# A change to a kernel

A Trainium2 kernel in Tile for eight cores. Each change is traced through the code before it is run; then its result is given, and at the end why.

## The inputs

From the reference program:

~~~python
kernel_name = 'mk_vit_tower_postln_d1_tok_img256_r4_0890c2'
~~~

The reference program's inputs, by name, type and shape, before any split over the cores:

~~~text
x: bfloat16 [128, 64, 64, 64]
L0_tok_ln_q_w: bfloat16 [64]
L0_tok_ln_q_b: bfloat16 [64]
L0_tok_Wq: bfloat16 [64, 64]
L0_tok_ln_kv_w: bfloat16 [64]
L0_tok_ln_kv_b: bfloat16 [64]
L0_tok_Wkv: bfloat16 [128, 64]
L0_tok_proj_w: bfloat16 [64, 64]
L0_tok_proj_b: bfloat16 [64]
L0_attn_w_qkv: bfloat16 [64, 192]
L0_attn_w_proj: bfloat16 [64, 64]
L0_attn_b_proj: bfloat16 [64]
L0_attn_slopes: bfloat16 [8]
L0_ffn_router_w: bfloat16 [8, 64]
L0_ffn_w1: bfloat16 [8, 64, 64]
L0_ffn_b1: bfloat16 [8, 64]
L0_ffn_w2: bfloat16 [8, 64, 64]
L0_ffn_b2: bfloat16 [8, 64]
~~~

## The kernel

This version passes the check below. Lines that stand in the diff are not repeated here, as marked.

~~~python
import concourse.bass as bass
import concourse.tile as tile
from concourse import mybir
F32 = mybir.dt.float32
BF = mybir.dt.bfloat16
AF = mybir.ActivationFunctionType
OP = mybir.AluOpType
AX = mybir.AxisListType
NPAIR = 8
EPS = 1e-5
def input_shard_spec():
    return {"x": (("core_a", "core_b", "hbm"), None, None, None)}
def kernel(tc, ins, outs):
    nc = tc.nc
    V, S, G, T, SY = nc.vector, nc.scalar, nc.gpsimd, nc.tensor, nc.sync
    x = ins["x"]
    out = outs[0]
    from contextlib import ExitStack
    with ExitStack() as es:
        cst = es.enter_context(tc.tile_pool(name="cst", bufs=1))
        xp = es.enter_context(tc.tile_pool(name="xp", bufs=4))
# ... lines 22 to 35 stand in the diff
        G.memset(idf[:], 0.0)
        G.affine_select(out=idf[:], in_=idf[:], compare_op=OP.not_equal, fill=1.0, base=0,
                        pattern=[[-1, 128]], channel_multiplier=1)
        idb = C([128, 128], BF, "idb")
        V.tensor_copy(idb[:], idf[:])
        onesbd = C([128, 128], BF, "onesbd")
        G.memset(onesbd[:], 0.0)
        G.memset(onesbd[0:64, 0:64], 1.0 / 64)
        G.memset(onesbd[64:128, 64:128], 1.0 / 64)
        cbd = C([128, 128], F32, "cbd")
        V.tensor_sub(cbd[:], idf[:], onesbd[:])
        cbd_b = C([128, 128], BF, "cbd_b")
        V.tensor_copy(cbd_b[:], cbd[:])
        cbd2_b = C([128, 128], BF, "cbd2_b")
        V.tensor_scalar_mul(cbd2_b[:], cbd[:], 2.0)
        poolw = C([128, 128], BF, "poolw")
        V.tensor_scalar_mul(poolw[:], idf[:], 1.0 / 16)
        cdup = C([64, 128], F32, "cdup")
        V.tensor_copy(cdup[:, 0:64], cbd[0:64, 0:64])
        V.tensor_copy(cdup[:, 64:128], cbd[0:64, 0:64])
        hm16 = C([128, 16], F32, "hm16")
        G.memset(hm16[:], 1.0)
        G.affine_select(out=hm16[:], in_=hm16[:], compare_op=OP.is_ge, fill=0.0, base=0,
                        pattern=[[-8, 16]], channel_multiplier=1)
        G.affine_select(out=hm16[:], in_=hm16[:], compare_op=OP.is_ge, fill=0.0, base=7,
                        pattern=[[8, 16]], channel_multiplier=-1)
        hm8 = C([128, 8], F32, "hm8")
        V.tensor_add(hm8[:], hm16[:, 0:8], hm16[:, 8:16])
        hsw = C([128, 2, 32], BF, "hsw")
        G.memset(hsw[:], 0.0)
        stw = C([128, 2, 32], BF, "stw")
        G.memset(stw[:], 0.0)
        for hf in range(2):
            V.tensor_copy(hsw[:, hf, 16 * hf:16 * hf + 16], hm16[:])
            G.memset(stw[0:64, hf, 16 * hf:16 * hf + 8], 1.0 / 64)
            G.memset(stw[64:128, hf, 16 * hf + 8:16 * hf + 16], 1.0 / 64)
        hbd = C([128, 128], F32, "hbd")
        V.tensor_copy(hbd[:].rearrange("p (a d) -> p a d", d=8), hm16[:].unsqueeze(2).to_broadcast([128, 16, 8]))
        def load(ap, shape, name, eng=None):
            t = C(shape, BF, name)
            (eng or S).dma_start(out=t[:], in_=ap)
            return t
        names = ["L0_tok_ln_q_w", "L0_tok_ln_q_b", "L0_tok_ln_kv_w", "L0_tok_ln_kv_b", "L0_tok_proj_b", "L0_attn_b_proj"]
        vecs = C([128, 6], BF, "vecs")
        b1raw = C([128, 4], BF, "b1raw")
        with nc.allow_non_contiguous_dma(reason="tiny vectors"):
            for i, nm in enumerate(names):
                for d in range(2):
                    S.dma_start(out=vecs[64 * d:64 * d + 64, i:i + 1], in_=ins[nm].rearrange("(p o) -> p o", o=1))
            S.dma_start(out=b1raw[:], in_=ins["L0_ffn_b1"].rearrange("(a b) f -> (b f) a", b=2))
        vf = C([128, 6], F32, "vf")
        V.tensor_copy(vf[:], vecs[:])
        b1 = C([128, 4], F32, "b1")
        V.tensor_copy(b1[:], b1raw[:])
        lnqw, lnqb, lnkw, lnkb, projb, bproj = [vf[:, i:i + 1] for i in range(6)]
        wkv = load(ins["L0_tok_Wkv"][:, :], [128, 64], "wkv")
        wq = load(ins["L0_tok_Wq"][:, :], [64, 64], "wq")
        prj = load(ins["L0_tok_proj_w"][:, :], [64, 64], "prj")
        wqkv = load(ins["L0_attn_w_qkv"][:, :], [64, 192], "wqkv")
        wpj = load(ins["L0_attn_w_proj"][:, :], [64, 64], "wpj")
        rw = load(ins["L0_ffn_router_w"][:, :], [8, 64], "rw")
        w1r = C([128, 8, 64], BF, "w1r")
        for d in range(2):
            S.dma_start(out=w1r[64 * d:64 * d + 64, :, :], in_=ins["L0_ffn_w1"].rearrange("e c f -> c e f"))
        w2r = C([128, 4, 64], BF, "w2r")
        S.dma_start(out=w2r[:], in_=ins["L0_ffn_w2"].rearrange("(a b) f c -> (b f) a c", b=2))
        b2r = load(ins["L0_ffn_b2"][:, :], [8, 64], "b2r")
        slop = C([128, 8], BF, "slop")
        S.dma_start(out=slop[:], in_=ins["L0_attn_slopes"].rearrange("(o h) -> o h", o=1).to_broadcast([128, 8]))
        nsl = C([128, 8], F32, "nsl")
        V.tensor_scalar_mul(nsl[:], slop[:], -1.0)
        def transpose_sb(src, rows, cols, name, dup=1):
            p = psA.tile([128, 128], BF, name="a", tag="a")
            T.transpose(p[0:cols, 0:rows], src, idb[0:rows, 0:rows])
            t = C([cols, dup * rows], F32, name)
            for d in range(dup):
                V.tensor_copy(t[:, d * rows:(d + 1) * rows], p[0:cols, 0:rows])
            return t
        def blockdiag(dst, ps, c0):
            G.memset(dst, 0.0)
            V.tensor_copy(dst[0:64, 0:64], ps[0:64, c0:c0 + 64])
            V.tensor_copy(dst[64:128, 64:128], ps[64:128, c0:c0 + 64])
        wkvT = transpose_sb(wkv[:], 128, 64, "wkvT")
        wkvTs = C([64, 128], F32, "wkvTs")
        V.tensor_scalar_mul(wkvTs[:], wkvT[:], lnkw[0:64])
        p = pa()
        T.matmul(p[:, 0:128], lhsT=cdup[:], rhs=wkvTs[:], start=True, stop=True)
        wk_bd = C([128, 128], BF, "wk_bd")
        blockdiag(wk_bd[:], p, 0)
        wv_bd = C([128, 128], BF, "wv_bd")
        G.memset(wv_bd[:], 0.0)
        wvv = wv_bd[:].rearrange("p (d i h) -> p i h d", i=2, h=8)
        for d in range(2):
            V.tensor_copy(wvv[64 * d:64 * d + 64, d, :, :], p[64 * d:64 * d + 64, 64:128].rearrange("p (h d) -> p h d", d=8))
        wqT = transpose_sb(wq[:], 64, 64, "wqT", dup=2)
        wqTs = C([64, 64], F32, "wqTs")
        V.tensor_scalar(wqTs[:], wqT[:, 0:64], lnqw[0:64], 0.125, op0=OP.mult, op1=OP.mult)
        p = pa()
        T.matmul(p[:, 0:64], lhsT=cdup[:], rhs=wqTs[:], start=True, stop=True)
        wq_bd = C([128, 128], BF, "wq_bd")
        blockdiag(wq_bd[:], p, 0)
        p = pa()
        T.matmul(p[:, 0:1], lhsT=wqT[:], rhs=lnqb[0:64], start=True, stop=True)
        bq = C([128, 1], F32, "bq")
        V.tensor_scalar_mul(bq[:], p[:, 0:1], 0.125)
        prjT = transpose_sb(prj[:], 64, 64, "prjT", dup=2)
        perm = C([64, 128], F32, "perm")
        V.tensor_copy(perm[:].rearrange("p (d i h) -> p i h d", i=2, h=8),
                      idf[0:64, 0:64].rearrange("p (h d) -> p h d", d=8).unsqueeze(1).to_broadcast([64, 2, 8, 8]))
        imk = C([128, 2], F32, "imk")
        for d in range(2):
            V.tensor_reduce(out=imk[:, d:d + 1], in_=hm16[:].rearrange("p (a i) -> p i a", i=2)[:, d, :], axis=AX.X, op=OP.add)
        prj_bd = C([128, 128], BF, "prj_bd")
        p = pa()
        idup = C([64, 128], F32, "idup")
        V.tensor_copy(idup[:, 0:64], idf[0:64, 0:64])
        V.tensor_copy(idup[:, 64:128], idf[0:64, 0:64])
        T.matmul(p[:, 0:64], lhsT=perm[:], rhs=prjT[:, 0:64], start=True, stop=True)
        for d in range(2):
            V.tensor_scalar_mul(prj_bd[:, 64 * d:64 * d + 64], p[:, 0:64], imk[:, d:d + 1])
        p = pa()
        wvTd = C([64, 128], F32, "wvTd")
        V.tensor_copy(wvTd[:, 0:64], wkvT[:, 64:128])
        V.tensor_copy(wvTd[:, 64:128], wkvT[:, 64:128])
        T.matmul(p[:, 0:1], lhsT=wvTd[:], rhs=lnkb[0:64], start=True, stop=True)
        bv = C([128, 1], F32, "bv")
        V.tensor_copy(bv[:], p[:, 0:1])
        p = pa()
        T.matmul(p[:, 0:1], lhsT=prjT[:], rhs=bv[0:64], start=True, stop=True)
        cprj = C([128, 1], F32, "cprj")
        V.tensor_add(cprj[:], p[:, 0:1], projb)
        wf = C([64, 192], F32, "wf")
        V.tensor_copy(wf[:], wqkv[:])
        lq_bd = C([128, 128], BF, "lq_bd")
        lk_bd = C([128, 128], BF, "lk_bd")
        lkv_bd = C([128, 256], BF, "lkv_bd")
        p = pa()
        T.matmul(p[:, 0:192], lhsT=idup[:], rhs=wf[:], start=True, stop=True)
        blockdiag(lq_bd[:], p, 0)
        blockdiag(lk_bd[:], p, 64)
        V.tensor_copy(lkv_bd[:, 0:128], lk_bd[:])
        blockdiag(lkv_bd[:, 128:256], p, 128)
        lqh = C([128, 8, 128], BF, "lqh")
        hcol = C([128, 8, 128], BF, "hcol")
        G.memset(hcol[:], 1.0)
# ... lines 181 to 187 stand in the diff
        wpc = C([128, 64], F32, "wpc")
        V.tensor_copy(wpc[:], p[:, 0:64])
        wpc_bd = C([128, 128], BF, "wpc_bd")
# ... lines 191 to 203 stand in the diff
        G.iota(jm[64:128], pattern=[[0, 1]], base=0, channel_multiplier=1, allow_small_or_imprecise_dtypes=True)
        irow = C([128, 64], F32, "irow")
        G.iota(irow[:], pattern=[[1, 64]], base=0, channel_multiplier=0, allow_small_or_imprecise_dtypes=True)
        dif = C([128, 64], F32, "dif")
        V.tensor_scalar(dif[:], irow[:], jm[:], 0.0, op0=OP.subtract, op1=OP.max)
        lm = C([128, 8, 64], F32, "lm")
        for h in range(8):
            S.activation(lm[:, h, :], dif[:], AF.Exp, scale=nsl[:, h:h + 1])
        V.tensor_scalar_mul(lm[:], lm[:], SC)
        for d in range(2):
            G.affine_select(out=lm[64 * d:64 * d + 64], in_=lm[64 * d:64 * d + 64], compare_op=OP.is_ge, fill=0.0, base=0,
                            pattern=[[0, 8], [1, 64]], channel_multiplier=-1)
        nslp = C([128, 1], F32, "nslp")
        ntmp = C([128, 8], F32, "ntmp")
        V.tensor_mul(ntmp[:], nsl[:], hm8[:])
        V.tensor_reduce(out=nslp[:], in_=ntmp[:], axis=AX.X, op=OP.add)
        qdt = C([128, 64], F32, "qdt")
        S.activation(qdt[:], irow[:], AF.Exp, scale=nslp[:])
        V.tensor_scalar_mul(qdt[:], qdt[:], SC)
        icol = C([128, 4], F32, "icol")
        for k, b0 in enumerate((64, 128, 192, 64)):
            G.iota(icol[:, k:k + 1], pattern=[[0, 1]], base=b0, channel_multiplier=-1, allow_small_or_imprecise_dtypes=True)
        V.tensor_scalar_max(icol[:], icol[:], 0.0)
        kdt = C([128, 4, 8], F32, "kdt")
        for k in range(4):
            S.activation(kdt[:, k, :], nsl[:], AF.Exp, scale=icol[:, k:k + 1])
        G.memset(kdt[64:128, 0, :], 0.0)
        G.memset(kdt[64:128, 3, :], 0.0)
        kdf = C([128, 4, 16, 8], F32, "kdf")
        for d in range(2):
            V.tensor_copy(kdf[:, :, 8 * d:8 * d + 8, :], kdt[:].unsqueeze(3).to_broadcast([128, 4, 8, 8]))
        w1p = C([128, 2, 4, 128], BF, "w1p")
        G.memset(w1p[:], 0.0)
        for d in range(2):
            V.tensor_copy(w1p[64 * d:64 * d + 64, d, :, :], w1r[64 * d:64 * d + 64].rearrange("p (a b) f -> p a (b f)", b=2))
        w2c = C([128, 4, 64], BF, "w2c")
        for a in range(4):
            p = psA.tile([128, 128], BF, name="a", tag="a")
            T.transpose(p[0:64, :], w2r[:, a, :], idb[:])
            w2T = C([64, 128], F32, "w2T%d" % a)
            V.tensor_copy(w2T[:], p[0:64, :])
            p2 = pa()
            T.matmul(p2[:, 0:64], lhsT=w2T[:], rhs=cdup[:, 0:64], start=True, stop=True)
            V.tensor_copy(w2c[:, a, :], p2[:, 0:64])
        rwT = transpose_sb(rw[:], 8, 64, "rwT")
        p = pa()
        T.matmul(p[:, 0:8], lhsT=idup[:], rhs=rwT[:], start=True, stop=True)
        rw_bd = C([128, 16], BF, "rw_bd")
        G.memset(rw_bd[:], 0.0)
        V.tensor_copy(rw_bd[0:64, 0:8], p[0:64, 0:8])
        V.tensor_copy(rw_bd[64:128, 8:16], p[64:128, 0:8])
        b2T = transpose_sb(b2r[:], 8, 64, "b2T")
        b2Td = C([64, 2, 16], F32, "b2Td")
        V.memset(b2Td[:], 0.0)
        V.tensor_copy(b2Td[:, 0, 0:8], b2T[:])
        V.tensor_copy(b2Td[:, 1, 8:16], b2T[:])
        b2c = C([16, 2, 64], BF, "b2c")
        for d in range(2):
            p = pa()
            T.matmul(p[0:16, 0:64], lhsT=b2Td[:, d, :], rhs=cdup[:, 0:64], start=True, stop=True)
            V.tensor_copy(b2c[:, d, :], p[0:16, 0:64])
# ... lines 265 to 304 stand in the diff
            qrs = wk.tile([128, 256], F32, name="qrs", bufs=1)
            rsqrt(qrs[:], qvp[:, 0:256], qrs[:])
            qn = wk.tile([128, 256], F32, name="qn", bufs=1)
# ... lines 308 to 355 stand in the diff
            G.tensor_mul(aw[:], er[:], rs[:].unsqueeze(1).to_broadcast([128, 16, 32]))
            awd = dr.tile([128, 512], BF, name="awd")
# ... lines 358 to 376 stand in the diff
            hf = wk.tile([128, 256], F32, name="hf", bufs=1)
            V.tensor_add(hf[:], h_ps[:, 0:256], pool_f[:])
            hhi = wk.tile([128, 256], BF, name="hhi")
# ... lines 380 to 386 stand in the diff
            lk = wk.tile([128, 256], BF, name="lk")
# ... lines 388 to 394 stand in the diff
            vtk = wk.tile([128, 2, 128], BF, name="vtk")
            S.copy(vtk[:], kv_ps[:].rearrange("p (c k) -> p c k", c=2)[:, :, 128:256])
            kdc = wk.tile([128, 4, 128], BF, name="kdc")
# ... lines 398 to 438 stand in the diff
                                 rhs=qbd[r0:r0 + 64, :, b0:b0 + 64], start=True, stop=True)
                    pm = ch.tile([128, 8, 64], BF, name="pm")
# ... lines 441 to 474 stand in the diff
            lg = wk.tile([128, 8, 8], F32, name="lg")
            V.tensor_copy(lg[:].rearrange("p a b -> p (a b)"), lg_ps[:, 0:64])
            m8 = wk.tile([128, 8, 8], F32, name="m8")
            for a in range(8):
                V.max(out=m8[:, a, :], in_=lg[:, a, :])
            sel = wk.tile([128, 8, 8], F32, name="sel")
# ... lines 481 to 487 stand in the diff
            V.tensor_reduce(out=z[:], in_=le[:], axis=AX.X, op=OP.add)
            lt = wk.tile([128, 8, 8], F32, name="lt")
            V.tensor_mul(lt[:], le[:], sel[:])
            den = wk.tile([128, 8], F32, name="den")
            V.tensor_reduce(out=den[:], in_=lt[:], axis=AX.X, op=OP.add)
            V.scalar_tensor_tensor(den[:], in0=z[:], scalar=1e-12, in1=den[:], op0=OP.mult, op1=OP.max)
            V.reciprocal(den[:], den[:])
# ... lines 495 to 584 stand in the diff
~~~

## The check

Each version is built for the chip and then run in the instruction-level simulator with its race detector on. The run must end, and the outputs must be finite and agree with the reference within bounds. A version can fail by a data race, a semaphore race, a deadlock, NaN or inf, wrong values, a read of memory that it has not written, or a refusal by the build. The simulator fills memory that was never written with NaN and refuses most reads of bytes that still belong to an earlier tile. Tile gives a tile its slot at its first write; tiles of one tag take their slots in the order in which the code first writes them, while other ready work may be reordered; a deadlock over slots is found when the kernel is built.

## Change 1, to the kernel above

~~~diff
--- before.py
+++ after.py
@@ -22,14 +22,16 @@
         wk = es.enter_context(tc.tile_pool(name="wk", bufs=2))
         ch = es.enter_context(tc.tile_pool(name="ch", bufs=4))
         dr = es.enter_context(tc.tile_pool(name="dr", bufs=2, space=bass.MemoryType.DRAM))
-        psA = es.enter_context(tc.tile_pool(name="psA", bufs=3, space=bass.MemoryType.PSUM))
-        psB = es.enter_context(tc.tile_pool(name="psB", bufs=2, space=bass.MemoryType.PSUM))
-        psH = es.enter_context(tc.tile_pool(name="psH", bufs=1, space=bass.MemoryType.PSUM))
+        psA = es.enter_context(tc.tile_pool(name="psA", bufs=2, space=bass.MemoryType.PSUM))
+        psD = es.enter_context(tc.tile_pool(name="psD", bufs=2, space=bass.MemoryType.PSUM))
+        psS = es.enter_context(tc.tile_pool(name="psS", bufs=1, space=bass.MemoryType.PSUM))
+        psL = es.enter_context(tc.tile_pool(name="psL", bufs=1, space=bass.MemoryType.PSUM))
         psY = es.enter_context(tc.tile_pool(name="psY", bufs=1, space=bass.MemoryType.PSUM))
+        psO = es.enter_context(tc.tile_pool(name="psO", bufs=1, space=bass.MemoryType.PSUM))
         def pa(name="a", dt=F32, n=512):
             return psA.tile([128, n], dt, name=name, tag="a")
-        def pb(name="b"):
-            return psB.tile([128, 512], F32, name=name, tag="b")
+        def pd(name="d"):
+            return psD.tile([128, 512], F32, name=name, tag="d")
         def C(shape, dt, name):
             return cst.tile(shape, dt, name=name)
         idf = C([128, 128], F32, "idf")
@@ -181,7 +183,6 @@
         for pat, bs, in (([[-1, 8], [0, 2], [1, 8], [0, 8]], 0),):
             G.affine_select(out=hcol[:], in_=hcol[:], compare_op=OP.is_equal, fill=0.0, base=bs, pattern=pat, channel_multiplier=0)
         V.tensor_mul(lqh[:], lq_bd[:].unsqueeze(1).to_broadcast([128, 8, 128]), hcol[:])
-        wvT = transpose_sb(wqkv[:, 128:192], 64, 64, "lwvT", dup=2)
         wpjT = transpose_sb(wpj[:], 64, 64, "wpjT", dup=2)
         p = pa()
         T.matmul(p[:, 0:64], lhsT=wpjT[:], rhs=cdup[:, 0:64], start=True, stop=True)
@@ -191,13 +192,6 @@
         G.memset(wpc_bd[:], 0.0)
         for d in range(2):
             V.tensor_copy(wpc_bd[64 * d:64 * d + 64, 64 * d:64 * d + 64], wpc[64 * d:64 * d + 64, :])
-        wpm = C([64, 8, 64], F32, "wpm")
-        for h in range(8):
-            V.tensor_scalar_mul(wpm[:, h, :], wpc[0:64, :], hm8[0:64, h:h + 1])
-        p = pa()
-        T.matmul(p[:], lhsT=wvT[:], rhs=wpm[:].rearrange("p a b -> p (a b)"), start=True, stop=True)
-        mp = C([128, 512], BF, "mp")
-        V.tensor_copy(mp[:], p[:])
         SC = 8.0 ** -0.5
         jm = C([128, 1], F32, "jm")
         G.iota(jm[0:64], pattern=[[0, 1]], base=0, channel_multiplier=1, allow_small_or_imprecise_dtypes=True)
@@ -265,40 +259,69 @@
         epsc = C([128, 1], F32, "epsc")
         V.memset(epsc[:], EPS)
         LNEXP = "natural_log_exp_and_others"
-        xts, sqs, abcs, hps, h2s, cbs = {}, {}, {}, {}, {}, {}
+        st = {}
         def rsqrt(out_, in_, tmp, scale=1.0):
             S.activation(tmp, in_, AF.Ln, bias=epsc[:], scale=scale)
             S.activation(out_, tmp, AF.Exp, scale=-0.5)
         def XV(t):
             return t[:].rearrange("p (ph i pw j) -> p i j ph pw", ph=16, i=4, pw=16, j=4)
+        def load_x(pr):
+            xt = xp.tile([128, 4096], BF, name="xt", tag="xt")
+            sq = xp.tile([128, 4096], BF, name="sq", tag="sq", bufs=2)
+            src = x[2 * pr:2 * pr + 2].rearrange("b c h w -> (b c) (h w)")
+            np_ = 4 if pr == 0 else 1
+            for k in range(np_):
+                w = 4096 // np_
+                SY.dma_start(out=xt[:, w * k:w * k + w], in_=src[:, w * k:w * k + w])
+            st[pr] = dict(xt=xt, sq=sq)
         def gL(pr):
-            xt = xp.tile([128, 4096], BF, name="xt", tag="xt", bufs=3)
-            SY.dma_start(out=xt[:], in_=x[2 * pr:2 * pr + 2].rearrange("b c h w -> (b c) (h w)"))
-            sq = xp.tile([128, 4096], BF, name="sq", tag="sq", bufs=2)
-            xts[pr], sqs[pr] = xt, sq
+            yield 0.0
+            load_x(pr)
             for k in range(4):
+                yield 0.3 + 0.1 * k
                 sl = slice(1024 * k, 1024 * k + 1024)
-                G.tensor_mul(sq[:, sl], xt[:, sl], xt[:, sl])
-                yield
-        def chunkmm(dst, lhsT, src, j, first=True, last=True):
+                xt, sq = st[pr]["xt"], st[pr]["sq"]
+                (V if pr == 0 and k % 2 else G).tensor_mul(sq[:, sl], xt[:, sl], xt[:, sl])
+        def chunkmm(dst, lhsT, src, j):
             for i in range(4):
                 T.matmul(dst[:, i * 128:(i + 1) * 128], lhsT=lhsT, rhs=src[:, i, :, 2 * j:2 * j + 2, :],
-                         start=(first and i == 0), stop=(last and i == 3), skip_group_check=True)
-        def gA(pr):
-            xv, sv = XV(xts[pr]), XV(sqs[pr])
+                         start=(i == 0), stop=(i == 3), skip_group_check=True)
+        def gA1(pr):
+            yield 0.05
+            d = st[pr]
+            xv, sv = XV(d["xt"]), XV(d["sq"])
             pl = pa("pl")
             for n in range(16):
                 T.matmul(pl[:, 0:256], lhsT=poolw[:], rhs=xv[:, n // 4, n % 4, :, :], start=(n == 0), stop=(n == 15), skip_group_check=True)
-            pool_f = wk.tile([128, 256], F32, name="pool_f")
-            S.activation(pool_f[:], pl[:, 0:256], AF.Identity, bias=cprj[:])
             pool_b = wk.tile([128, 256], BF, name="pool_b")
             S.copy(pool_b[:], pl[:, 0:256])
-            hps[pr] = pool_f
-            yield
+            pool_f = wk.tile([128, 256], F32, name="pool_f", bufs=3)
+            S.activation(pool_f[:], pl[:, 0:256], AF.Identity, bias=cprj[:])
+            d["pool_f"] = pool_f
+            yield 0.15
             qst = pa("qst")
             T.matmul(qst[:, 0:256], lhsT=cbd_b[:], rhs=pool_b[:], start=True, stop=True)
             qsq = wk.tile([128, 256], BF, name="qsq")
             S.activation(qsq[:], qst[:, 0:256], AF.Square)
+            def stat(src, name):
+                dst = pa(name)
+                for hf in range(2):
+                    for i in range(4):
+                        for g in range(4):
+                            j = 4 * hf + g
+                            T.matmul(dst[32 * g:32 * g + 32, i * 128:(i + 1) * 128],
+                                     lhsT=stw[:, hf, :], rhs=src[:, i, :, 2 * j:2 * j + 2, :],
+                                     start=(hf == 0 and i == 0), stop=(hf == 1 and i == 3), skip_group_check=True)
+                return dst
+            yield 0.25
+            mean_ps = stat(xv, "mean")
+            msq = wk.tile([128, 512], F32, name="msq", bufs=1)
+            S.activation(msq[:], mean_ps[:], AF.Square)
+            yield 0.45
+            ex2_ps = stat(sv, "ex2")
+            var = wk.tile([128, 512], F32, name="var", bufs=1)
+            V.tensor_sub(var[:], ex2_ps[:], msq[:])
+            yield 0.66
             qvp = pa("qvp")
             T.matmul(qvp[:, 0:256], lhsT=onesbd[:], rhs=qsq[:], start=True, stop=True)
             T.matmul(qvp[:, 256:512], lhsT=wq_bd[:], rhs=pool_b[:], start=True, stop=True)
@@ -308,48 +331,39 @@
             V.tensor_mul(qn[:], qvp[:, 256:512], qrs[:])
             qb = wk.tile([128, 256], BF, name="qb")
             V.tensor_scalar_add(qb[:], qn[:], bq[:])
-            yield
-            mean_ps = pb("mean")
-            ex2_ps = pb("ex2")
-            for (dst, src, w) in ((mean_ps, xv, stw), (ex2_ps, sv, stw)):
-                for hf in range(2):
-                    for i in range(4):
-                        for g in range(4):
-                            j = 4 * hf + g
-                            T.matmul(dst[32 * g:32 * g + 32, i * 128:(i + 1) * 128],
-                                     lhsT=w[:, hf, :], rhs=src[:, i, :, 2 * j:2 * j + 2, :],
-                                     start=(hf == 0 and i == 0), stop=(hf == 1 and i == 3), skip_group_check=True)
-                yield
-            msq = wk.tile([128, 512], F32, name="msq", bufs=1)
-            S.activation(msq[:], mean_ps[:], AF.Square)
-            var = wk.tile([128, 512], F32, name="var")
-            V.tensor_sub(var[:], ex2_ps[:], msq[:])
+            d["qb"] = qb
+            yield 0.7
             rst = wk.tile([128, 512], F32, name="rst")
             rsqrt(rst[:], var[:], var[:])
-            yield
-            s_ps = pb("s")
+            d["rst"] = rst
+        def gA2(pr):
+            d = st[pr]
+            xv, qb, rst = XV(d["xt"]), d["qb"], d["rst"]
+            s_ps = psS.tile([128, 512], F32, name="s", tag="s")
             for j in range(8):
-                kp = pa("kp")
+                yield 0.02 + 0.05 * j
+                kp = pd("kp")
                 chunkmm(kp, wk_bd[:], xv, j)
                 pkq = ch.tile([128, 16, 32], BF, name="pkq")
                 V.tensor_mul(pkq[:], kp[:].rearrange("p (n q) -> p n q", n=16),
                              qb[:, 32 * j:32 * j + 32].unsqueeze(1).to_broadcast([128, 16, 32]))
                 T.matmul(s_ps[32 * (j % 4):32 * (j % 4) + 32, :], lhsT=hsw[:, j // 4, :],
                          rhs=pkq[:].rearrange("p n q -> p (n q)"), start=(j // 4 == 0), stop=(j // 4 == 1), skip_group_check=True)
-                yield
+            yield 0.45
             ss = wk.tile([128, 16, 32], BF, name="ss")
             V.tensor_mul(ss[:].rearrange("p n q -> p (n q)"), s_ps[:], rst[:])
             mx = wk.tile([128, 32], BF, name="mx")
             V.tensor_reduce(out=mx[:], in_=ss[:].rearrange("p n q -> p q n"), axis=AX.X, op=OP.max)
             sd = wk.tile([128, 16, 32], BF, name="sd")
             V.tensor_sub(sd[:], ss[:], mx[:].unsqueeze(1).to_broadcast([128, 16, 32]))
-            yield
+            yield 0.6
             ee = wk.tile([128, 16, 32], BF, name="ee")
             S.activation(ee[:], sd[:], AF.Exp)
-            sm = wk.tile([128, 32], F32, name="sm")
-            V.tensor_reduce(out=sm[:], in_=ee[:].rearrange("p n q -> p q n"), axis=AX.X, op=OP.add)
+            sm = pd("sm")
+            for n in range(16):
+                T.matmul(sm[:, 0:32], lhsT=idb[:], rhs=ee[:, n, :], start=(n == 0), stop=(n == 15), skip_group_check=True)
             rs = wk.tile([128, 32], F32, name="rs")
-            V.reciprocal(rs[:], sm[:])
+            V.reciprocal(rs[:], sm[:, 0:32])
             er = wk.tile([128, 16, 32], F32, name="er", bufs=1)
             G.tensor_mul(er[:].rearrange("p n q -> p (n q)"), ee[:].rearrange("p n q -> p (n q)"), rst[:])
             aw = wk.tile([128, 16, 32], BF, name="aw")
@@ -358,19 +372,20 @@
             SY.dma_start(out=awd[:], in_=aw[:].rearrange("p n q -> p (n q)"))
             abc = wk.tile([128, 8, 512], BF, name="abc")
             src = awd[:].rearrange("(a i) t -> i a t", i=16)
-            for d in range(8):
-                SY.dma_start(out=abc[16 * d:16 * d + 16, :, :], in_=src)
-            abcs[pr] = abc
-            yield
-        def gB(pr):
-            xv, abc, pool_f = XV(xts[pr]), abcs[pr], hps[pr]
-            h_ps = psH.tile([128, 512], F32, name="h", tag="h")
+            for k in range(8):
+                SY.dma_start(out=abc[16 * k:16 * k + 16, :, :], in_=src)
+            d["abc"] = abc
+        def gB1(pr):
+            d = st[pr]
+            xv, abc, pool_f = XV(d["xt"]), d["abc"], d["pool_f"]
             av = wk.tile([128, 8, 16, 32], BF, name="av", bufs=1)
             for j in range(8):
-                vp = pa("vp")
+                yield 0.04 + 0.05 * j
+                vp = pd("vp")
                 chunkmm(vp, wv_bd[:], xv, j)
                 V.tensor_mul(av[:, j, :, :].rearrange("p n q -> p (n q)"), vp[:], abc[:, (j % 4) * 2 + j // 4, :])
-                yield
+            yield 0.45
+            h_ps = pd("h")
             for n in range(16):
                 T.matmul(h_ps[:, 0:256].rearrange("p (j q) -> p j q", j=8), lhsT=prj_bd[:], rhs=av[:, :, n, :], start=(n == 0),
                          stop=(n == 15), skip_group_check=True)
@@ -380,7 +395,7 @@
             S.copy(hhi[:], hf[:])
             hlo = wk.tile([128, 256], BF, name="hlo")
             V.scalar_tensor_tensor(hlo[:], in0=hf[:], scalar=bproj, in1=hhi[:], op0=OP.add, op1=OP.subtract)
-            yield
+            yield 0.55
             qk_ps = pa("qk")
             T.matmul(qk_ps[:, 0:256], lhsT=lq_bd[:], rhs=hhi[:], start=True, stop=True)
             T.matmul(qk_ps[:, 256:512], lhsT=lk_bd[:], rhs=hhi[:], start=True, stop=True)
@@ -388,7 +403,7 @@
             S.copy(lk[:], qk_ps[:, 256:512])
             qdc = wk.tile([128, 3, 64], BF, name="qdc")
             V.tensor_mul(qdc[:], qk_ps[:, 64:256].rearrange("p (b i) -> p b i", b=3), qdt[:].unsqueeze(1).to_broadcast([128, 3, 64]))
-            yield
+            yield 0.6
             kv_ps = pa("kvp")
             for c in range(2):
                 T.matmul(kv_ps[:, 256 * c:256 * c + 256], lhsT=hhi[:, 128 * c:128 * c + 128], rhs=lkv_bd[:], start=True, stop=True)
@@ -398,41 +413,29 @@
             V.tensor_mul(kdc[:, 0:3, :], kv_ps[:, 0:128].unsqueeze(1).to_broadcast([128, 3, 128]),
                          kdf[:, 0:3].rearrange("p k a d -> p k (a d)"))
             V.tensor_mul(kdc[:, 3, :], kv_ps[:, 256:384], kdf[:, 3].rearrange("p a d -> p (a d)"))
-            yield
-            st_ps = pa("st")
+            qbd = wk.tile([128, 8, 256], BF, name="qbd")
+            for hg in range(4):
+                yield 0.62 + 0.06 * hg
+                qp = pa("qp")
+                for k in range(2):
+                    T.matmul(qp[:, 256 * k:256 * k + 256], lhsT=lqh[:, 2 * hg + k, :], rhs=hhi[:], start=True, stop=True)
+                S.copy(qbd[:, 2 * hg:2 * hg + 2, :].rearrange("p a b -> p (a b)"), qp[:])
+            yield 0.85
+            st_ps = pd("st")
             T.matmul(st_ps[:, 0:384], lhsT=vtk[:, 0, :], rhs=kdc[:, 0:3, :].rearrange("p a b -> p (a b)"), start=True, stop=False, skip_group_check=True)
             T.matmul(st_ps[:, 256:384], lhsT=vtk[:, 1, :], rhs=kdc[:, 3, :], start=False, stop=True, skip_group_check=True)
             stm = wk.tile([128, 3, 128], BF, name="stm")
             V.tensor_mul(stm[:], st_ps[:, 0:384].rearrange("p (b k) -> p b k", b=3), hbd[:].unsqueeze(1).to_broadcast([128, 3, 128]))
-            sp_ps = pa("sp")
-            for b in range(3):
-                T.matmul(sp_ps[:, 128 * b:128 * b + 128], lhsT=stm[:, b, :], rhs=wpc_bd[:], start=True, stop=True)
-            spb = wk.tile([128, 3, 128], BF, name="spb")
-            S.copy(spb[:].rearrange("p a b -> p (a b)"), sp_ps[:, 0:384])
-            yield
-            qbd = wk.tile([128, 8, 256], BF, name="qbd", bufs=1)
-            for hg in range(4):
-                qp = pa("qp")
-                for k in range(2):
-                    T.matmul(qp[:, 256 * k:256 * k + 256], lhsT=lqh[:, 2 * hg + k, :], rhs=hhi[:], start=True, stop=True)
-                S.copy(qbd[:, 2 * hg:2 * hg + 2, :].rearrange("p a b -> p (a b)"), qp[:])
-                yield
-            y = psY.tile([128, 2, 512], F32, name="y", tag="y")
-            for par in range(2):
-                for k, src in enumerate((hhi, hlo)):
-                    T.matmul(y[:, par, 0:128].rearrange("p (b i) -> p b i", b=2), lhsT=cbd_b[:],
-                             rhs=src[:].rearrange("p (b e i) -> p e b i", b=2, e=2)[:, par, :, :], start=(k == 0), stop=False, skip_group_check=True)
-            for b in range(1, 4):
-                T.matmul(y[:, b % 2, 64 * (b // 2):64 * (b // 2) + 64], lhsT=spb[:, b - 1, :], rhs=qdc[:, b - 1, :],
-                         start=False, stop=False, skip_group_check=True)
+            d.update(hhi=hhi, hlo=hlo, lk=lk, qdc=qdc, vtk=vtk, qbd=qbd, stm=stm)
+        def gB2(pr):
+            d = st[pr]
+            hhi, hlo, lk, qdc, vtk, qbd, stm = [d[k] for k in ("hhi", "hlo", "lk", "qdc", "vtk", "qbd", "stm")]
+            o_ps = psL.tile([128, 512], F32, name="lo", tag="lo")
             for c in range(2):
                 for im in range(2):
+                    yield 0.03 + 0.1 * (2 * c + im)
                     r0 = 64 * im
-                    vq_ps = pa("vq")
-                    T.matmul(vq_ps[:], lhsT=hhi[r0:r0 + 64, 128 * c:128 * c + 128], rhs=mp[r0:r0 + 64, :], start=True, stop=True)
-                    vq = ch.tile([128, 512], BF, name="vq")
-                    S.copy(vq[:], vq_ps[:])
-                    sc_ps = pa("sc")
+                    sc_ps = pd("sc")
                     for e in range(2):
                         b0 = 128 * c + 64 * e
                         T.matmul(sc_ps[64 * e:64 * e + 64, :], lhsT=lk[r0:r0 + 64, b0:b0 + 64],
@@ -441,34 +444,49 @@
                     V.tensor_mul(pm[:].rearrange("p a b -> p (a b)"), sc_ps[:], lm[:].rearrange("p a b -> p (a b)"))
                     for h in range(8):
                         for e in range(2):
-                            T.matmul(y[r0:r0 + 64, e, 64 * c:64 * c + 64], lhsT=vq[64 * e:64 * e + 64, 64 * h:64 * h + 64],
-                                     rhs=pm[64 * e:64 * e + 64, h, :], start=False, stop=(h == 7 and c == 1), skip_group_check=True)
-                    yield
-            yc = y[:, :, 0:128]
-            ysq = wk.tile([128, 2, 128], BF, name="ysq")
-            S.activation(ysq[:], yc, AF.Square)
+                            c0 = 128 * c + 64 * im + 8 * h
+                            T.matmul(o_ps[64 * e:64 * e + 64, c0:c0 + 8], lhsT=pm[64 * e:64 * e + 64, h, :],
+                                     rhs=vtk[64 * e:64 * e + 64, c, 64 * im + 8 * h:64 * im + 8 * h + 8],
+                                     start=True, stop=True, skip_group_check=True)
+            yield 0.42
+            ob = wk.tile([128, 2, 128], BF, name="ob")
+            S.copy(ob[:].rearrange("p a b -> p (a b)"), o_ps[:, 0:256])
+            oT = pa("oT")
+            for c in range(2):
+                T.matmul(oT[:, 128 * c:128 * c + 128], lhsT=ob[:, c, :], rhs=idb[:], start=(c == 0), stop=False, skip_group_check=True)
+            for b in range(1, 4):
+                T.matmul(oT[:, 64 * b:64 * b + 64], lhsT=stm[:, b - 1, :], rhs=qdc[:, b - 1, :],
+                         start=False, stop=(b == 3), skip_group_check=True)
+            oTb = wk.tile([128, 256], BF, name="oTb")
+            S.copy(oTb[:], oT[:, 0:256])
+            yield 0.5
+            y = psY.tile([128, 512], F32, name="y", tag="y")
+            for k, src in enumerate((hhi, hlo)):
+                T.matmul(y[:, 0:256], lhsT=cbd_b[:], rhs=src[:], start=(k == 0), stop=False, skip_group_check=True)
+            T.matmul(y[:, 0:256], lhsT=wpc_bd[:], rhs=oTb[:], start=False, stop=True, skip_group_check=True)
+            ysq = wk.tile([128, 256], BF, name="ysq")
+            S.activation(ysq[:], y[:, 0:256], AF.Square)
+            yield 0.72
             yv = pa("yv")
-            T.matmul(yv[:, 0:256], lhsT=onesbd[:], rhs=ysq[:].rearrange("p a b -> p (a b)"), start=True, stop=True)
-            yrs = wk.tile([128, 2, 128], F32, name="yrs")
-            rsqrt(yrs[:].rearrange("p a b -> p (a b)"), yv[:, 0:256], yrs[:].rearrange("p a b -> p (a b)"))
-            yield
-            h2 = wk.tile([128, 2, 2, 64], F32, name="h2", bufs=1)
-            V.tensor_mul(h2[:].rearrange("p b e i -> p e b i"), yc.rearrange("p e (b i) -> p e b i", b=2),
-                         yrs[:].rearrange("p e (b i) -> p e b i", b=2))
-            h2f = h2[:].rearrange("p b e i -> p (b e i)")
+            T.matmul(yv[:, 0:256], lhsT=onesbd[:], rhs=ysq[:], start=True, stop=True)
+            yrs = wk.tile([128, 256], F32, name="yrs")
+            rsqrt(yrs[:], yv[:, 0:256], yrs[:])
+            yield 0.78
+            h2 = wk.tile([128, 256], F32, name="h2", bufs=1)
+            V.tensor_mul(h2[:], y[:, 0:256], yrs[:])
             h2h = wk.tile([128, 256], BF, name="h2h", bufs=4)
-            S.copy(h2h[:], h2f)
+            S.copy(h2h[:], h2[:])
             h2l = wk.tile([128, 256], BF, name="h2l", bufs=4)
-            V.tensor_sub(h2l[:], h2f, h2h[:])
-            h2s[pr] = (h2h, h2l)
-            yield
+            V.tensor_sub(h2l[:], h2[:], h2h[:])
+            d["h2"] = (h2h, h2l)
         def TQ(t):
             return t[:].rearrange("p (q t) -> p t q", t=2)
         def gR(u):
-            lg_ps = pa("lg")
+            yield 0.0
+            lg_ps = pd("lg")
             for k2 in range(2):
                 for t in range(2):
-                    for k, src in enumerate(h2s[2 * u + k2]):
+                    for k, src in enumerate(st[2 * u + k2]["h2"]):
                         c0 = 32 * k2 + 16 * t
                         T.matmul(lg_ps[:, c0:c0 + 16], lhsT=TQ(src)[:, t, :], rhs=rw_bd[:],
                                  start=(c0 == 0 and k == 0), stop=(k2 == 1 and t == 1 and k == 1), skip_group_check=True)
@@ -481,7 +499,6 @@
             V.tensor_tensor(sel[:], lg[:], m8[:, :, 1:2].to_broadcast([128, 8, 8]), op=OP.is_ge)
             ld = wk.tile([128, 8, 8], F32, name="ld")
             V.tensor_sub(ld[:], lg[:], m8[:, :, 0:1].to_broadcast([128, 8, 8]))
-            yield
             le = wk.tile([128, 8, 8], F32, name="le")
             S.activation(le[:], ld[:], AF.Exp)
             z = wk.tile([128, 8], F32, name="z")
@@ -495,90 +512,93 @@
             cw = wk.tile([128, 8, 8], BF, name="cw")
             V.tensor_mul(cw[:], lt[:], den[:].unsqueeze(2).to_broadcast([128, 8, 8]))
             ct = wk.tile([16, 4, 128], BF, name="ct")
-            cp = psA.tile([128, 4, 128], BF, name="cp", tag="a")
+            cp = psD.tile([128, 4, 128], BF, name="cp", tag="d")
             for k in range(4):
                 T.transpose(cp[0:16, k, :], cw[:].rearrange("p (k i) e -> p k (i e)", k=4)[:, k, :], idb[:])
             V.tensor_copy(ct[:], cp[0:16])
             ctd = dr.tile([16, 512], BF, name="ctd")
             SY.dma_start(out=ctd[:], in_=ct[:].rearrange("p k q -> p (k q)"))
-            cb = wk.tile([128, 4, 2, 512], BF, name="cb", bufs=1)
+            cb = wk.tile([128, 4, 2, 512], BF, name="cb")
             srcv = ctd[:].rearrange("(i a b) n -> b a i n", i=2, a=4)
             for e2 in range(2):
                 for im in range(2):
                     SY.dma_start(out=cb[64 * e2:64 * e2 + 64, :, im, :], in_=srcv[e2, :, im, :].unsqueeze(0).to_broadcast([64, 4, 512]))
-            cbs[u] = (ct, cb)
-            yield
-        def gC(u):
-            ct, cb = cbs[u]
-            o = psY.tile([128, 2, 512], F32, name="o", tag="y")
-            for k2 in range(2):
-                h2h, h2l = h2s[2 * u + k2]
-                for t in range(2):
-                    ob = o[:, k2, 128 * t:128 * t + 128]
-                    for k, src in enumerate((h2h, h2l)):
-                        T.matmul(ob, lhsT=TQ(src)[:, t, :], rhs=cbd2_b[:], start=(t == 0 and k == 0), stop=False, skip_group_check=True)
-                    T.matmul(ob, lhsT=ct[:, 2 * k2 + t, :], rhs=b2c[:].rearrange("p a b -> p (a b)"), start=False, stop=False, skip_group_check=True)
+            st["c%d" % u] = (ct, cb, wk.tile([128, 4, 128], BF, name="mine"))
+        def gC(pr):
+            u, k2 = pr // 2, pr % 2
+            yield 0.14
+            ct, cb, mine = st["c%d" % u]
+            h2h, h2l = st[pr]["h2"]
             S.preload_act_table(AF.Gelu)
+            o = psO.tile([128, 512], F32, name="o", tag="o")
+            for t in range(2):
+                ob = o[:, 128 * t:128 * t + 128]
+                for k, src in enumerate((h2h, h2l)):
+                    T.matmul(ob, lhsT=TQ(src)[:, t, :], rhs=cbd2_b[:], start=(t == 0 and k == 0), stop=False, skip_group_check=True)
+                T.matmul(ob, lhsT=ct[:, 2 * k2 + t, :], rhs=b2c[:].rearrange("p a b -> p (a b)"), start=False, stop=False, skip_group_check=True)
             for a in range(4):
-                for k2 in range(2):
-                    h2h, h2l = h2s[2 * u + k2]
-                    hp = pa("hp")
-                    for im in range(2):
-                        T.matmul(hp[:, 256 * im:256 * im + 256], lhsT=w1p[:, im, a, :], rhs=TQ(h2h), start=True, stop=True)
-                    ge = ch.tile([128, 2, 256], BF, name="ge")
-                    S.activation(ge[:].rearrange("p a b -> p (a b)"), hp[:], AF.Gelu, bias=b1[:, a:a + 1])
-                    gc = ch.tile([128, 2, 2, 128], BF, name="gc")
-                    (V if u == 3 else G).tensor_mul(gc[:].rearrange("p i t q -> p i (t q)"), ge[:], cb[:, a, :, 256 * k2:256 * k2 + 256])
-                    for im in range(2):
-                        for t in range(2):
-                            T.matmul(o[:, k2, 128 * t + 64 * im:128 * t + 64 * im + 64], lhsT=gc[:, im, t, :], rhs=w2c[:, a, :],
-                                     start=False, stop=(a == 3), skip_group_check=True)
-                yield
+                yield 0.2 + 0.08 * a
+                hp = pa("hp")
+                for im in range(2):
+                    T.matmul(hp[:, 256 * im:256 * im + 256], lhsT=w1p[:, im, a, :], rhs=TQ(h2h), start=True, stop=True)
+                ge = ch.tile([128, 2, 256], BF, name="ge")
+                S.activation(ge[:].rearrange("p a b -> p (a b)"), hp[:], AF.Gelu, bias=b1[:, a:a + 1])
+                gc = ch.tile([128, 2, 2, 128], BF, name="gc")
+                (V if pr >= 6 else G).tensor_mul(gc[:].rearrange("p i t q -> p i (t q)"), ge[:], cb[:, a, :, 256 * k2:256 * k2 + 256])
+                for im in range(2):
+                    for t in range(2):
+                        T.matmul(o[:, 128 * t + 64 * im:128 * t + 64 * im + 64], lhsT=gc[:, im, t, :], rhs=w2c[:, a, :],
+                                 start=False, stop=(a == 3), skip_group_check=True)
+            yield 0.5
             S.preload_act_table_set(LNEXP)
-            osq = wk.tile([128, 2, 256], F32, name="osq", bufs=1)
-            S.activation(osq[:], o[:, :, 0:256], AF.Square)
-            ov = wk.tile([128, 8], F32, name="ov")
-            V.tensor_reduce(out=ov[:], in_=osq[:].rearrange("p k (g c) -> p (k g) c", c=64), axis=AX.X, op=OP.add)
+            yield 0.62
+            osq = wk.tile([128, 256], F32, name="osq", bufs=1)
+            S.activation(osq[:], o[:, 0:256], AF.Square)
+            ov = wk.tile([128, 4], F32, name="ov")
+            V.tensor_reduce(out=ov[:], in_=osq[:].rearrange("p (g c) -> p g c", c=64), axis=AX.X, op=OP.add)
+            yield 0.75
             rsqrt(ov[:], ov[:], ov[:], scale=1.0 / 64)
-            mine = wk.tile([128, 4, 128], BF, name="mine")
-            for k2 in range(2):
-                V.tensor_mul(mine[:, 2 * k2:2 * k2 + 2, :].rearrange("p i (t c) -> p t i c", t=2),
-                             o[:, k2, 0:256].rearrange("p (t i c) -> p t i c", t=2, i=2),
-                             ov[:, 4 * k2:4 * k2 + 4].rearrange("p (t i) -> p t i", t=2).unsqueeze(3).to_broadcast([128, 2, 2, 64]))
-            yield
-            every = wk.tile([128, 8, 4, 128], BF, name="every")
-            with tc.collective(replica_groups=[list(range(8))], shared_outs=[every[:]], sems=1) as cc:
-                (recv,) = cc.sems
-                cc.remote_dma_broadcast_einops(every[:].rearrange("p r a b -> p r (a b)"), mine[:].rearrange("p a b -> p (a b)"),
-                                               remote_sem=recv, repeat="R p f -> S p R f")
-                cc.wait_inc(recv, 16, acquire=[every[:]])
-            ovw = out.rearrange("(r s i) (p t) c -> s r p i (t c)", r=8, s=4, t=2)
-            for r in range(8):
-                (SY if r % 2 or u < 3 else S).dma_start(out=ovw[u, r], in_=every[:, r, :, :])
-            yield
-        def seq(*gs):
-            for g in gs:
-                yield from g
+            V.tensor_mul(mine[:, 2 * k2:2 * k2 + 2, :].rearrange("p i (t c) -> p t i c", t=2),
+                         o[:, 0:256].rearrange("p (t i c) -> p t i c", t=2, i=2),
+                         ov[:].rearrange("p (t i) -> p t i", t=2).unsqueeze(3).to_broadcast([128, 2, 2, 64]))
+            if k2 == 1:
+                yield 0.95
+                every = wk.tile([128, 8, 4, 128], BF, name="every")
+                with tc.collective(replica_groups=[list(range(8))], shared_outs=[every[:]], sems=1) as cc:
+                    (recv,) = cc.sems
+                    cc.remote_dma_broadcast_einops(every[:].rearrange("p r a b -> p r (a b)"), mine[:].rearrange("p a b -> p (a b)"),
+                                                   remote_sem=recv, repeat="R p f -> S p R f")
+                    cc.wait_inc(recv, 16, acquire=[every[:]])
+                ovw = out.rearrange("(r s i) (p t) c -> s r p i (t c)", r=8, s=4, t=2)
+                for r in range(8):
+                    (SY if r % 2 or u < 3 else S).dma_start(out=ovw[u, r], in_=every[:, r, :, :])
         def merge(*gs):
-            gs = list(gs)
-            while gs:
-                for g in list(gs):
-                    try:
-                        next(g)
-                    except StopIteration:
-                        gs.remove(g)
+            live = []
+            for k, g in enumerate(gs):
+                live.append([next(g), k, g])
+            while live:
+                e = min(live)
+                try:
+                    e[0] = next(e[2])
+                except StopIteration:
+                    live.remove(e)
         with tc.manual_schedule(engines={mybir.EngineType.Activation}):
             S.preload_act_table_set(LNEXP)
-            merge(gL(0))
-            for t in range(NPAIR + 1):
+            merge(gL(0), gA1(0))
+            for t in range(12):
                 gs = []
+                if t >= 4 and t % 2 == 0:
+                    gs.append(gR((t - 4) // 2))
+                if t + 1 < NPAIR:
+                    gs += [gL(t + 1)]
+                if 1 <= t and t - 1 < NPAIR:
+                    gs.append(gB1(t - 1))
+                if 2 <= t and t - 2 < NPAIR:
+                    gs.append(gB2(t - 2))
                 if t < NPAIR:
-                    gs.append(gA(t))
+                    gs.append(gA2(t))
+                if 4 <= t:
+                    gs.append(gC(t - 4))
                 if t + 1 < NPAIR:
-                    gs.append(gL(t + 1))
-                if t >= 1:
-                    gs.append(gB(t - 1))
-                if t >= 3 and t % 2 == 1:
-                    gs.append(seq(gR((t - 3) // 2), gC((t - 3) // 2)))
+                    gs += [gA1(t + 1)]
                 merge(*gs)
-            merge(seq(gR(3), gC(3)))
~~~

### Trace

1. Diff by hunk.
 - Pools: psA 3→2, psB and psH removed; psD(2), psS, psL, psO (1 each) added; psY kept. `pb` becomes `pd`, tag "d".
 - Constants `wvT`, `wpm`, `mp` removed.
 - `load_x`/`gL`: xt on the pool's 4 buffers, sq on 2; four square chunks, each after a numeric yield. `gA1` takes pooling, statistics, `qb`, `rst`.
 - `gA2`: scores in psS, `sm` now in PSUM through matmuls.
 - `gB1`: `h` in psD; qbd with 2 buffers; `stm` kept for later.
 - `gB2`: attention output in psL, then `oT`, `y` in one bank.
 - `gR`/`gC`: `lg`, `cp` in psD; `cb` with 2 buffers; `gC` per pair, `o` in psO; `mine` shared by two pairs.
 - `merge`: ordered by yielded number; the loop over t runs 12 times.

2. PSUM space. Every pool tile is at most [128, 512] F32, 2 KiB per partition, one bank. 2+2+1+1+1+1 = 8 banks, which is all that the Trainium skill's PSUM page gives. The old sum was 3+2+1+2 = 8, since the old `y` was [128, 2, 512]. It fits.

3. Do names exist when generators start? `live.append([next(g), k, g])` runs each generator to its first yield. `gA2(t)` reads `d["qb"]` and `d["rst"]` there; `gA1(t)` filled both in the previous merge (for t=0, in `merge(gL(0), gA1(0))`). `gB1(t-1)` needs `d["abc"]`, set by `gA2(t-1)` one merge earlier. `gB2(t-2)` needs the `d.update` of `gB1(t-2)`, also one merge earlier. `gA1` yields 0.05 before `st[pr]`, and `gL` runs `load_x` at 0.0. All keys exist.

4. Does `min(live)` order pieces by the number yielded just before them? Yes: an entry carries the value last yielded, and `next` then runs the code after that yield. Ties go to the smaller k.

5. The first merge by hand, `gL(0)` with k=0 and `gA1(0)` with k=1:
 - 0.0: `load_x(0)`, four loads into xt; gL now at 0.3.
 - 0.05: pool; 0.15: qst; 0.25: `mean_ps = stat(xv, "mean")`; gA1 now at 0.45.
 - 0.3: sq columns 0 to 1023, on G; gL now at 0.4.
 - 0.4: sq columns 1024 to 2047, on V; gL now at 0.5.
 - 0.45: `ex2_ps = stat(sv, "ex2")`; gA1 now at 0.66.
 - 0.5: sq columns 2048 to 3071.
 - 0.6: sq columns 3072 to 4095.
 So the ex2 statistic is emitted before the last two square chunks.

6. Does that statistic read the late chunks? `sv = XV(d["sq"])` with "p (ph i pw j) -> p i j ph pw" gives ph a stride of 4·16·4 = 256 columns. `src[:, i, :, 2 * j:2 * j + 2, :]` takes ph 2j and 2j+1, where j = 4*hf + g.
 - hf=0, g=0: ph 0 and 1, columns 0 to 511: written at 0.3.
 - hf=0, g=3: ph 6 and 7, columns 1536 to 2047: written at 0.4.
 - hf=1, g=0: j=4, ph 8 and 9, columns 2048 to 2559: the write is emitted at 0.5, later.
 - hf=1, g=3: j=7, ph 14 and 15, columns 3584 to 4095: the write is emitted at 0.6, later.
 All 16 matmuls of hf=1 read half of sq that no earlier line has written.

7. Can the dependency tracking put the late writes first? It works in code order. A read followed by a write is a write-after-read, so chunks 2 and 3 wait for the matmuls rather than precede them. Nothing else writes `sq`: `load_x` only allocates it. In the old code `merge(gL(0))` finished before `gA(0)`, so all four chunks preceded the ex2 matmuls. For pair 0 the second half of its sq slot is memory never written, and every schedule that keeps dependencies reads it.

8. Later pairs: `gL(t+1)` and `gA1(t+1)` share a merge with the same numbers, so pairs 1 to 7 repeat this. From pair 2 on, the sq slot (2 buffers) last held an earlier pair's squares. Pair 0 meets the fault first.

9. What does the bad read feed? `V.tensor_sub(var[:], ex2_ps[:], msq[:])`, then `rsqrt` into `rst`, then the attention weights. NaN would follow, but only after the unwritten bytes are read.

10. Slot cycles on tags "a" and "d": kp, vp, sm, h, st, sc, lg and cp are each written and last read between two yields; likewise pl, qst, mean, ex2, qvp, qk, kvp, qp, oT, yv and hp. No later tile needs a slot whose last reader comes after it. `s`, `lo`, `y` and `o` live within one generator, with one such generator per merge. No cycle appears.

11. `o_ps` in psL: e=0 contracts rows 0–63 into partitions 0–63; e=1 contracts rows 64–127 into partitions 64–127. These are two row tiles in one bank, but on disjoint quadrants. The Trainium skill measured the error for different row tiles in one bank × quadrant, while its quoted vendor rule warns per bank. That leaves some doubt, and it comes after step 7 in time. Each write has `start=True` and nothing accumulates across them, so cleared bits lose no sum.

12. `oT`: the c=0 matmul starts and clears the bank; c=1 with `start=False` finds clear bits and overwrites. The three stm terms then add onto columns 64–255. In `y` the three matmuls form one group. Sound.

13. `sm` is read from PSUM by `V.reciprocal`, which VectorE may do; G touches only SBUF tiles (`er`, `aw`, sq, gc).

14. Weighing: the read in step 6 is fixed by the constants 0.45 against 0.5 and 0.6, occurs in the first merge, and is certain on every schedule. The doubt in step 11 is only possible, and later. The forecast is that the run stops on a read of sq columns 2048 to 4095 that were never written; the NaN they would carry is the same fault's consequence.

Verdict before the run: it reads memory that it has not written, or goes out of bounds (chance of passing: 4 in 100).

### Result

The version was refused by the build.

~~~text
ValueError: Not enough space for pool "ch" with 16 kb per partition, max_allocated=0 in MemoryType.SB. There was 13.75 kb per partition left
Pool allocated at kernel.py:30
~~~

## Trying a fix

The message refuses pool `ch`: 16 KiB asked, 13.75 KiB left, 2.25 KiB short. `pkq`, `pm`, `ge` and `gc` take 1 KiB each, times four. The change gave `xt` the pool's four 8 KiB buffers where three stood, 8 KiB more, and doubled `cb` and `qbd`, 12 KiB more. A repair must free 2.25 KiB. Merge t uses only xt(t-1), xt(t) and xt(t+1), so three buffers keep the new overlap, whereas `qbd` needs two. Two hidden faults are mended too. Step 6: ex2 at 0.45 precedes square writes at 0.5 and 0.6. And `st_ps` is value channel by key channel, but the new `oT` matmul contracts stm's partitions with qdc's key channels; the removed `sp_ps` step had turned it round. Swapping the operands gives key by value.

~~~diff
--- before.py
+++ after.py
@@ -267,5 +267,5 @@
             return t[:].rearrange("p (ph i pw j) -> p i j ph pw", ph=16, i=4, pw=16, j=4)
         def load_x(pr):
-            xt = xp.tile([128, 4096], BF, name="xt", tag="xt")
+            xt = xp.tile([128, 4096], BF, name="xt", tag="xt", bufs=3)
             sq = xp.tile([128, 4096], BF, name="sq", tag="sq", bufs=2)
             src = x[2 * pr:2 * pr + 2].rearrange("b c h w -> (b c) (h w)")
@@ -318,5 +318,5 @@
             msq = wk.tile([128, 512], F32, name="msq", bufs=1)
             S.activation(msq[:], mean_ps[:], AF.Square)
-            yield 0.45
+            yield 0.62
             ex2_ps = stat(sv, "ex2")
             var = wk.tile([128, 512], F32, name="var", bufs=1)
@@ -423,6 +423,7 @@
             yield 0.85
             st_ps = pd("st")
-            T.matmul(st_ps[:, 0:384], lhsT=vtk[:, 0, :], rhs=kdc[:, 0:3, :].rearrange("p a b -> p (a b)"), start=True, stop=False, skip_group_check=True)
-            T.matmul(st_ps[:, 256:384], lhsT=vtk[:, 1, :], rhs=kdc[:, 3, :], start=False, stop=True, skip_group_check=True)
+            for b in range(3):
+                T.matmul(st_ps[:, 128 * b:128 * b + 128], lhsT=kdc[:, b, :], rhs=vtk[:, 0, :], start=(b == 0), stop=False, skip_group_check=True)
+            T.matmul(st_ps[:, 256:384], lhsT=kdc[:, 3, :], rhs=vtk[:, 1, :], start=False, stop=True, skip_group_check=True)
             stm = wk.tile([128, 3, 128], BF, name="stm")
             V.tensor_mul(stm[:], st_ps[:, 0:384].rearrange("p (b k) -> p b k", b=3), hbd[:].unsqueeze(1).to_broadcast([128, 3, 128]))
~~~

Three `xt` buffers free 8 KiB: 21.75 KiB are left for the 16 KiB of `ch`. The reused slot's last reader, `gB1(t-2)`, is emitted one merge earlier, so no slot cycle arises. At 0.62 all four square chunks precede ex2, and `var` is still ready before 0.7. The swapped state product has the same shape and one clearing start. What remains is the doubt over two row tiles in the bank of `o_ps`, or another hidden slip; success is likely. Chance of passing: 82 in 100.

The patched version passed the check.

The run confirms that the three hunks together pass; no hunk was tested alone, and the version was not run on a chip, so the pass does not settle step 11's doubt over two row tiles in the bank of `o_ps`. The patch cures the refusal and both hidden faults for the check. It gives up the fourth `xt` buffer, so load t+1 waits for `gB1(t-2)`. "`qbd` needs two" is false: `gB2` last reads `qbd` at 0.33, before `gB1` writes at 0.62, so one buffer would also do.

## Why change 1 failed

A pool takes its tags' sizes times their buffers, and all SBUF pools share one budget per partition; the message and the code show it. Before the change, `bufs=3` on `xt` and `bufs=1` on `cb` and `qbd` helped to keep the sum within that budget. For the hidden faults: a read is ordered only after writes that the code emits before it, as `merge(gL(0))` once did for `sq`; and a matmul contracts the partitions of both operands, so those must carry the same channels.

On a chip. The build refuses this version, so no program exists and nothing reaches a chip.

The trace in hindsight. Step 2 counted PSUM banks only and ended "It fits"; no step summed SBUF. Step 1 listed "xt on the pool's 4 buffers", and `qbd` and `cb` with 2 buffers, and none was converted to bytes. Those three alone add 20 KiB. The shapes are printed, so a sum of `cst`, `xp`, `wk` and `ch` could be set against the Trainium skill's roughly 208 KiB on its SBUF page before any run.

Steps 5 to 8 remain a sound reading of the code, but the build stopped before that fault could run. The patched version does not have it.

Step 12 is false where it calls `oT` sound: it followed the cleared bits and the groups, not which channels lie on the partitions of `stm`. Wrong values are likely from that, but no run showed them alone. Step 14's forecast, that the run stops on a read of `sq`, is false: the step ranked a simulator fault without settling the build.

To carry over. When a change adds or enlarges SBUF tiles, adds buffers or drops `bufs=` overrides, add every SBUF pool's tag sizes times buffers in bytes against about 208 KiB before tracing order; a PSUM bank count does not cover SBUF.
